# A change to a kernel

A Trainium2 kernel in raw Bass. Each change is traced through the code before it is run; then its result is given, and at the end why.

## The inputs

From the reference program:

~~~python
kernel_name = 'mk_adj_preln_d4_adj_r2_91ec05'
~~~

The reference program's inputs, by name, type and shape:

~~~text
x: float32 [4096, 128]
adj: float32 [4096, 4096]
L0_gnn_W: float32 [128, 128]
L0_gnn_b: float32 [128]
L1_gnn_weight: float32 [128, 128]
L1_gnn_bias: float32 [128]
L2_gnn_W: float32 [128, 128]
L2_gnn_b: float32 [128]
L3_gnn_weights: float32 [128, 128]
~~~

## The kernel

This version passes the check below. Parts that the changes do not touch are left out, as marked.

~~~python
import concourse.bass as bass
from concourse import mybir
from contextlib import ExitStack
FP32 = mybir.dt.float32
FP32R = mybir.dt.float32r
ALU = mybir.AluOpType
ACT = mybir.ActivationFunctionType
N = 4096
F = 128
P = 128
LAYERS = 4
SLAB = 512
SLABS = N // SLAB
TILES = SLAB // P
CHUNKS = N // SLAB
UNIT = 2 * SLAB
LAST = CHUNKS - 1
RING = 7
SPLIT = 4
RING_PER_SLAB = 2 * LAST
UNITS_PER_SLAB = 2 * CHUNKS
LN_EPS = 1e-5
TINY = 1e-15
TINY2 = TINY * TINY
MAXNORM = 1.0 - 1e-5
CLIP = 1.0 - 1e-7
ATANH_MAX = 6.1030338227611125
SERIES_BELOW = 0.25
SERIES = [1.0 / 11, 1.0 / 9, 1.0 / 7, 1.0 / 5, 1.0 / 3]
STEPS_AT = {0: ["stats"], 1: ["sum"], 2: ["turn_deg"], 3: ["deg1", "ln"], 5: ["rows"], 7: ["h", "scale", "own", "own"],
            8: ["turn_h"], 9: ["hT", "own_rows"], 10: ["times_w", "evac"], 11: ["s_next"]}
def first_pass(i):
# ... lines 33 to 35 left out
    steps, pos, own, turn = [], 0, 0, 0
    while pos <= 11 or below or late or above:
# ... lines 38 to 53 left out
        elif mine:
            steps.append(("below", mine.pop(0)))
        turn = 1 - turn
        pos += 1
    return steps
FIRST_PASS = [first_pass(i) for i in range(SLABS + 1)]
def ring_order():
    units = [u for steps in FIRST_PASS for name, u in steps if name in ("below", "above")]
    for i in range(SLABS - 3, -1, -1):
        units += [(i, c, h) for c in range(LAST - 1, i, -1) for h in range(2)]
    return units
def split_order():
    units = [u for steps in FIRST_PASS for name, u in steps if name in ("below", "own")]
    for i in range(SLABS - 2, -1, -1):
        units += [(i, c, h) for c in range(LAST, i, -1) for h in range(2)]
    return units
RING0 = ring_order()
SPLIT0 = split_order()
PASS1_RING = 2 * (6 * (SLABS - 1) + LAST)
PASS1_SPLIT = 2 * (SLABS * (SLABS - 1) // 2 + SLABS)
EVACS0 = 2 * SLABS - 1
ABOVE = [u for u in RING0[:PASS1_RING] if u[1] > u[0]]
AT = dict(turn_o=1, x=4, ln=6, h=8, turn_h=7, hT=10, times_w=9, s_next=12)
AT_HYP = dict(turn_o=1, relu=4, post1=5, post2=7, tanh=8, x=9, ln=11, h=12, turn_h=11, hT=14, times_w=13, s_next=15)
AT_HYP0 = dict(turn_o=1, relu=4, post1=4, post2=5, tanh=6, x=6, ln=7, h=8, turn_h=7, hT=9, times_w=9, s_next=11)
GROUPS = [(6, 2), (4, 2), (2, 2), (1, 1), (0, 1)]
PASS2 = len(SPLIT0) - PASS1_SPLIT
POST0 = dict(turn_o=0, x=3, ln=5, h=6, turn_h=5, hT=7, times_w=6, s_next=8)
POST0_LAST = dict(turn_o=1, x=4, ln=5, h=6, turn_h=5, hT=7, times_w=6, s_next=8)
HYP_PAIR = [9, 12, 14, 15, 17, 19]
HYP_ONE = [13, 15, 16, 17, 18, 19]
HYP_LAST = [8, 9, 10, 11, 12, 13]
def schedule():
    at = {}
    for n in range(SLABS):
        base, steps = (7 * n, POST0) if n < SLABS - 1 else (PASS2, POST0_LAST)
        for name, off in steps.items():
            at.setdefault(base + off, []).append((name, n))
    for q, (slab, width) in enumerate(GROUPS):
        n = LAST - slab
        base, offs = (7 * n, HYP_PAIR if width == 2 else HYP_ONE) if slab else (PASS2, HYP_LAST)
        for k, off in enumerate(offs):
            at.setdefault(base + off, []).append((f"hyp{k + 1}", q))
    return at
SCHEDULE = schedule()
def split_index(layer, slab, u):
    return layer * SLABS * UNITS_PER_SLAB + slab * UNITS_PER_SLAB + u
def ring_laps(layer, slab):
    return len(RING0) // RING + (layer - 1) * SLABS * RING_PER_SLAB // RING + slab * (RING_PER_SLAB // RING)
def evac_index(layer, slab):
    return EVACS0 + (layer - 1) * SLABS + slab
def slab0_chunks(layer):
    return list(range(LAST, -1, -1)) if layer == 1 else list(range(CHUNKS))
def place(layer, slab):
    return LAST - slab if layer == 1 else slab
def build(nc, adj, adj_rows, x_in, w_in, bias_in, out):
    ctx = ExitStack()
    with ctx:
        def sb(name, shape, dt=FP32):
            return ctx.enter_context(nc.sbuf_tensor(name, shape, dt))
        def pb(name, shape):
            return ctx.enter_context(nc.psum_tensor(name, shape, FP32))
        def sem(name):
            return ctx.enter_context(nc.semaphore(name))
        raw = sb("raw", [P, RING, UNIT])
        res = sb("res", [P, SLABS, 2 * UNIT])
        diag0 = sb("diag0", [P, 2 * UNIT])
        diag1 = sb("diag1", [P, 2 * UNIT])
        diag = [diag0, diag1]
        hi = sb("hi", [P, SPLIT, UNIT], FP32R)
        lo = sb("lo", [P, SPLIT, UNIT], FP32R)
        x = sb("x", [P, N // P, F])
        s_next = sb("s_next", [P, N // P, F])
        s_hi = sb("s_hi", [P, N // P, F], FP32R)
        s_lo = sb("s_lo", [P, N // P, F], FP32R)
        w = sb("w", [P, LAYERS, F])
        bias = sb("bias", [P, 3, F])
        hyp_b = sb("hyp_b", [P, 1, F])
        o_sb = sb("o_sb", [P, SLAB])
        h = sb("h", [P, TILES, F])
        hT = sb("hT", [P, SLAB])
        above = sb("above", [P, 2, TILES, CHUNKS])
        above_sum = sb("above_sum", [P, TILES])
# ... lines 137 to 142 left out
        deg1 = sb("deg1", [P, TILES])
        minus_half = sb("minus_half", [P, TILES])
        half = sb("half", [P, 2, 2 * TILES])
        stats = sb("stats", [P, TILES, 6])
        mv = sb("mv", [P, TILES, 2])
        var_eps = sb("var_eps", [P, TILES])
        rstd = sb("rstd", [P, TILES])
        ln_scale = sb("ln_scale", [P, TILES])
        ln_bias = sb("ln_bias", [P, TILES])
        spare = sb("spare", [P, 1])
        junk_a = diag1[:, 0:UNIT].rearrange("p (t f) -> p t f", f=F)
        junk_v = diag1[:, UNIT:2 * UNIT].rearrange("p (t f) -> p t f", f=F)
        sq = sb("sq", [P, 2, 2 * TILES])
        nrm = sb("nrm", [P, 2, 2 * TILES])
        hyp = sb("hyp", [P, 32, 2 * TILES])
        bstat = sb("bstat", [P, 16])
        acc = [pb(f"acc{b}", [P, SLAB]) for b in range(2)]
        row_ps = [pb(f"row_ps{b}", [P, SLAB]) for b in range(2)]
        deg_ps = pb("deg_ps", [P, TILES])
        o_ps = pb("o_ps", [P, TILES, P])
        h_ps = pb("h_ps", [P, SLAB])
        m_ps = pb("m_ps", [P, TILES, F])
        raw_landed = [sem(f"raw_landed{n}") for n in range(RING)]
        res_landed = sem("res_landed")
        diag_landed = sem("diag_landed")
# ... lines 168 to 175 left out
        s_hi_ready = sem("s_hi_ready")
# ... lines 177 to 188 left out
        post_tanh = sem("post_tanh")
        x_ready = sem("x_ready")
        stats_ready = sem("stats_ready")
        mv_ready = sem("mv_ready")
        var_ready = sem("var_ready")
        rstd_ready = sem("rstd_ready")
        scale_ready = sem("scale_ready")
        ln_ready = sem("ln_ready")
        h_ready = sem("h_ready")
        h_turned = sem("h_turned")
        hT_ready = sem("hT_ready")
        m_ready = sem("m_ready")
        hyp_sq = sem("hyp_sq")
        hyp_step = sem("hyp_step")
        hyp_to_pool = sem("hyp_to_pool")
        hyp_pow = sem("hyp_pow")
        hyp_to_act = sem("hyp_to_act")
        hyp_act = sem("hyp_act")
        m_copied = sem("m_copied")
        hyp_done = sem("hyp_done")
        bias_step = sem("bias_step")
        bias_pow = sem("bias_pow")
        bias_tanh = sem("bias_tanh")
        HYP_TO_ACT = 3 * len(GROUPS)
        HYP_TO_POOL = 2 * len(GROUPS)
        LINKS = {0: 1, 1: 6, 2: 1, 3: 0}
        def rows(t, slab, k=None):
            return t[:, bass.ds(slab * TILES, TILES), :] if k is None else t[:, bass.ds(slab * TILES + k, 1), :]
        def d_of(slab, k=None):
            return scale_d[:, bass.ds(slab * TILES, TILES)] if k is None else scale_d[:, bass.ds(slab * TILES + k, 1)]
        def source0(unit):
            i, c, hh = unit
            if c == LAST:
                return res[:, i, hh * UNIT:(hh + 1) * UNIT], res_landed, 16 * (i + 1)
            if c == i:
                return diag[i % 2][:, hh * UNIT:(hh + 1) * UNIT], diag_landed, 16 * (i + 1)
            n = RING0.index(unit) if c < i else len(RING0) - 1 - RING0[::-1].index(unit)
            return raw[:, n % RING, :], raw_landed[n % RING], 16 * (n // RING + 1)
        def source(layer, slab, u, chunks):
            c, hh = chunks[u // 2], u % 2
            if c == LAST:
                return res[:, bass.ds(slab, 1), hh * UNIT:(hh + 1) * UNIT], None, None
            r = u - (2 if LAST in chunks[:u // 2] else 0)
            return raw[:, r % RING:r % RING + 1, :], raw_landed[r % RING], (ring_laps(layer, slab) + r // RING + 1) * 16
        def slabs_of(eng, layer, body):
            body(layer, 0, slab0_chunks(layer))
            with eng.Fori(0, (SLABS - 2) // 2) as it:
                body(layer, it * 2 + 1, list(range(CHUNKS)), 1)
                body(layer, it * 2 + 2, list(range(CHUNKS)), 0)
            body(layer, SLABS - 1, list(range(CHUNKS)))
        def table(layer, slab):
            first = isinstance(slab, int) and slab == 0
            if layer == (2 if first else 1):
                return AT_HYP0 if first else AT_HYP
            return AT
        block = ctx.enter_context(nc.Block())
        @block.sync
        def _(sp):
            def load_unit(slot, row, user, used, landed, adj=adj):
                if user is not None:
                    sp.wait_ge(user, used)
                sp.dma_start(raw[:, slot, :], adj[bass.ds(row, P), :]).then_inc(landed, 16)
            def row_of(i, c, hh):
                return ((i * CHUNKS + c) * 2 + hh) * P
            def user_of(n):
                if n < PASS1_RING and RING0[n] in ABOVE:
                    return above_ready, ABOVE.index(RING0[n]) + 1
                return lo_ready, SPLIT0.index(RING0[n]) + 1
            def load0(n):
                user, used = user_of(n - RING) if n >= RING else (None, None)
                above = n < PASS1_RING and RING0[n] in ABOVE
                load_unit(n % RING, row_of(*RING0[n]), user, used, raw_landed[n % RING], adj_rows if above else adj)
# ... lines 261 to 279 left out
            def body(layer, slab, chunks, parity=None):
                skip = 2 if layer == 1 else 0
                first = isinstance(slab, int) and slab == 0
                for r, (c, hh) in enumerate((c, hh) for c in chunks if c != LAST for hh in range(2)):
                    if r >= RING:
                        u = r - RING + (skip if first else 0)
                        user, used = lo_ready, split_index(layer, slab, u) + 1
                    elif first and layer == 1:
                        user, used = user_of(len(RING0) - RING + r)
                    else:
                        user, used = lo_ready, split_index(layer, slab, r + RING + skip) - UNITS_PER_SLAB + 1
                    load_unit(r % RING, slab * (CHUNKS * 2 * P) + (c * 2 + hh) * P, user, used, raw_landed[r % RING])
            for layer in range(1, LAYERS):
                slabs_of(sp, layer, body)
        @block.scalar
        def _(act):
            def split_hi(src, landed, value, g, slot):
                if landed is not None:
                    act.wait_ge(landed, value)
                if not isinstance(g, int) or g >= SPLIT:
                    act.wait_ge(unit_used, g - SPLIT + 1)
                nc.scalar.copy(hi[:, slot:slot + 1, :] if len(src.shape) == 3 else hi[:, slot, :], src).then_inc(hi_ready, 1)
            def free_acc(units, bank, dst):
                act.wait_ge(unit_used, units)
                nc.scalar.copy(dst, acc[bank][:]).then_inc(acc_free, 1)
            def squares(src, kind, at):
                for k in range(TILES):
                    last = nc.scalar.activation(junk_a[:, kind * TILES + k, :], src[:, k:k + 1, :], ACT.Square,
                                                accum_out=sq[:, kind, at + k:at + k + 1])
                return last
            def h_step(p, slab):
                act.wait_ge(ln_ready, p + 1)
                if not isinstance(p, int) or p >= 1:
                    act.wait_ge(h_turned, p)
                for k in range(TILES):
                    last = nc.scalar.activation(h[:, k:k + 1, :], rows(x, slab, k), ACT.Relu,
                                                bias=ln_bias[:, k:k + 1], scale=ln_scale[:, k:k + 1])
                last.then_inc(h_ready, 1)
            def hT_step(p):
                act.wait_ge(h_turned, p + 1)
                if not isinstance(p, int) or p >= 1:
                    act.wait_ge(m_ready, p)
                nc.scalar.copy(hT[:], h_ps[:]).then_inc(hT_ready, 1)
            def s_next_step(p, slab, seen):
                act.wait_ge(m_ready, p + 1)
                if seen is not None:
                    act.wait_ge(s_lo_ready, seen)
                nc.scalar.copy(rows(s_next, slab), m_ps[:]).then_inc(m_copied, 1)
            def split_s(layer, slab):
                m = layer * SLABS + place(layer, slab)
                if layer == 1:
                    act.wait_ge(hyp_done, place(layer, slab) + 1)
                else:
                    act.wait_ge(m_copied, m + 1)
                nc.scalar.copy(rows(s_hi, slab), rows(s_next, slab)).then_inc(s_hi_ready, 1)
            def after(n, slab, at, table, layer):
                p = n + SLABS
                if at == table.get("relu"):
                    q = n - SLABS
                    act.wait_ge(o_turned, n + 1)
                    act.wait_ge(h_turned, p)
                    act.wait_ge(hyp_pow, HYP_TO_POOL + q)
                    nc.scalar.activation(h[:], o_ps[:], ACT.Relu).then_inc(relu_ready, 1)
                    squares(o_ps, 0, 0)
                    act.wait_ge(relu_ready, 2 * q + 1)
                    squares(h, 1, 0).then_inc(relu_ready, 1)
                if at == table.get("tanh"):
                    act.wait_ge(hyp_to_act, HYP_TO_ACT + n - SLABS + 1)
                    nc.scalar.activation(hyp[:, 2, 0:TILES], hyp[:, 1, 0:TILES], ACT.Tanh).then_inc(post_tanh, 1)
                if at == table["h"]:
                    h_step(p, slab)
                if at == table["hT"]:
                    hT_step(p)
                if at == table["s_next"]:
                    s_next_step(p, slab, layer * SLABS)
            def scheduled(t):
                for name, n in SCHEDULE.get(t, []):
                    if name[:3] != "hyp":
                        p, slab = n + SLABS, LAST - n
                        half_at = next(slab - s0 for s0, width in GROUPS if s0 <= slab < s0 + width) * TILES
                        q = next(q for q, (s0, width) in enumerate(GROUPS) if s0 <= slab < s0 + width)
                    else:
                        q = n
                        w4 = GROUPS[q][1] * TILES
                        V = lambda i: hyp[:, i, 0:w4]
                    if name == "h":
                        h_step(p, slab)
                        if q >= 1:
                            act.wait_ge(hyp_to_pool, 2 * q - 1)
                        act.wait_ge(h_ready, p + 1)
                        squares(h, 0, half_at).then_inc(hyp_sq, 1)
                    if name == "hT":
                        hT_step(p)
                    if name == "s_next":
                        s_next_step(p, slab, SLABS)
                        act.wait_ge(m_copied, p + 1)
                        squares(rows(s_next, slab), 1, half_at).then_inc(hyp_sq, 1)
                    if name == "hyp2":
                        act.wait_ge(hyp_to_act, 3 * q + 1)
                        nc.scalar.activation(V(1), V(0), ACT.Ln, bias=1.0)
                        nc.scalar.activation(V(2), V(0), ACT.Ln, bias=1.0, scale=-1.0).then_inc(hyp_act, 1)
                    if name == "hyp3":
                        act.wait_ge(hyp_to_act, 3 * q + 2)
                        nc.scalar.activation(V(8), V(7), ACT.Tanh).then_inc(hyp_act, 1)
                    if name == "hyp5":
                        act.wait_ge(hyp_pow, 2 * q + 2)
                        nc.scalar.activation(V(20), V(18), ACT.Ln, bias=1.0)
                        nc.scalar.activation(V(21), V(16), ACT.Ln).then_inc(hyp_act, 1)
                    if name == "hyp6":
                        act.wait_ge(hyp_to_act, 3 * q + 3)
                        for k in range(w4):
                            sk = rows(s_next, GROUPS[q][0], k)
                            last = nc.scalar.activation(sk, sk, ACT.Copy, scale=hyp[:, 24, k:k + 1])
                        last.then_inc(hyp_act, 1)
            act.wait_ge(pool_consts, 2)
            nc.scalar.copy(ident_r[:], ident[:])
            nc.scalar.mul(mean_r[:], ones[:], 1.0 / P).then_inc(act_consts, 1)
            act.wait_ge(consts_landed, 48)
            nc.scalar.activation(junk_a[:, 0, :], bias[:, 1, :], ACT.Square, accum_out=bstat[:, 0:1]).then_inc(bias_step, 1)
            act.wait_ge(bias_step, 3)
            nc.scalar.activation(bstat[:, 4:5], bstat[:, 3:4], ACT.Tanh).then_inc(bias_tanh, 1)
            def split0(g):
                src, landed, value = source0(SPLIT0[g])
                split_hi(src, landed, value, g, g % SPLIT)
# ... lines 404 to 460 left out
            def send(n, slab):
                act.wait_ge(x_ready, n + 1)
                act.dma_start(out[:, bass.ds(slab * TILES, TILES), :], rows(x, slab)).then_inc(out_landed, 16)
            for layer in range(1, LAYERS):
                slabs_of(act, layer, body)
# ... lines 466 to 471 left out
        def _(dve):
            steps = {}
            def link(s, ins, base=0):
                steps[s.name] = steps.get(s.name, 0) + 1
                ins.then_inc(s, 1)
                dve.wait_ge(s, base + steps[s.name])
            def split_lo(src, g, slot):
                dve.wait_ge(hi_ready, g + 1)
                flat = len(src.shape) == 2
                hs = hi[:, slot, :] if flat else hi[:, slot:slot + 1, :]
                ls = lo[:, slot, :] if flat else lo[:, slot:slot + 1, :]
                last = nc.vector.tensor_tensor(ls, src, hs.bitcast(FP32), ALU.subtract)
                last.then_inc(lo_ready, 1)
                return last
            def x_step(n, slab, layer):
                src = layer - 1
                base = (n - src * SLABS) * LINKS[src]
                if src != 1:
                    steps[post_step[src].name] = 0
                dve.wait_ge(o_turned, n + 1)
                xs = rows(x, slab)
                if src in (0, 2):
                    dve.wait_ge(h_turned, n + SLABS)
                    if src == 0 and n >= 1:
                        dve.wait_ge(hyp_sq, 2 * n - 1)
                    for k in range(TILES):
                        last = nc.vector.scalar_tensor_tensor(h[:, k:k + 1, :], o_ps[:, k:k + 1, :], d_of(slab, k),
                                                              bias[:, src:src + 1, :], ALU.mult, ALU.add)
                    link(post_step[src], last, base)
                    if src == 0:
                        last = nc.vector.scalar_tensor_tensor(xs, h[:], 0.0, xs, ALU.max, ALU.add)
                    else:
                        last = nc.vector.tensor_tensor(xs, h[:], xs, ALU.add)
                if src == 3:
                    last = nc.vector.scalar_tensor_tensor(xs, o_ps[:], 0.0, xs, ALU.max, ALU.add)
                if src == 1:
                    q = n - SLABS
                    st = post_step[1]
                    g, vn, rv, out_scale = (hyp[:, r, 0:TILES] for r in (6, 1, 8, 11))
                    dve.wait_ge(post_tanh, q + 1)
                    steps[st.name] = 4
                    link(st, nc.vector.scalar_tensor_tensor(hyp[:, 9, 0:TILES], hyp[:, 2, 0:TILES], MAXNORM, rv,
                                                            ALU.min, ALU.mult), base)
                    link(st, nc.vector.tensor_tensor(out_scale, hyp[:, 9, 0:TILES], g, ALU.mult), base)
                    for k in range(TILES):
                        xk = rows(x, slab, k)
                        last = nc.vector.scalar_tensor_tensor(xk, h[:, k:k + 1, :], hyp[:, 11, k:k + 1], xk,
                                                              ALU.mult, ALU.add)
                last.then_inc(x_ready, 1)
                assert steps[post_step[src].name] == LINKS[src], steps
            def carry_wait():
                nc.vector.memset(spare[:], 0.0)
            def post1_step(n):
                dve.wait_ge(relu_ready, 2 * (n - SLABS) + 2)
                nc.vector.tensor_scalar(sq[:, :, 0:TILES], sq[:, :, 0:TILES], TINY2, None,
                                        ALU.max).then_inc(hyp_to_pool, 1)
            def post2_step(n):
                q, st = n - SLABS, post_step[1]
                base = q * LINKS[1]
                steps[st.name] = 0
                un, rn = nrm[:, 0, 0:TILES], nrm[:, 1, 0:TILES]
                iu, g, v, vn, rv = (hyp[:, r, 0:TILES] for r in (4, 6, 7, 1, 8))
                dve.wait_ge(hyp_pow, HYP_TO_POOL + q + 1)
                link(st, nc.vector.reciprocal(iu, un), base)
                link(st, nc.vector.scalar_tensor_tensor(g, un, ATANH_MAX, iu, ALU.min, ALU.mult), base)
                link(st, nc.vector.tensor_tensor(v, g, rn, ALU.mult), base)
                nc.vector.tensor_scalar(vn, v, TINY, None, ALU.max).then_inc(hyp_to_act, 1)
                dve.wait_ge(hyp_to_act, HYP_TO_ACT + q + 1)
                link(st, nc.vector.reciprocal(rv, vn), base)
            def stats_step(p, slab, xr):
                if xr is not None:
                    dve.wait_ge(x_ready, xr)
                    carry_wait()
                for k in range(TILES):
                    last = nc.vector.bn_stats(stats[:, k, :], rows(x, slab, k))
                last.then_inc(stats_ready, 1)
                dve.wait_ge(stats_ready, p + 1)
# ... lines 549 to 552 left out
                dve.wait_ge(mv_ready, p + 1)
                nc.vector.tensor_scalar(var_eps[:], mv[:, :, 1], LN_EPS, None, ALU.add).then_inc(var_ready, 1)
            def ln_step(p, slab, layer):
                dve.wait_ge(rstd_ready, p + 1)
                if not isinstance(p, int) or p >= 1:
                    dve.wait_ge(h_ready, p)
                if layer == 2:
                    nc.vector.tensor_tensor(ln_scale[:], rstd[:], d_of(slab), ALU.mult).then_inc(scale_ready, 1)
                else:
                    nc.vector.tensor_copy(ln_scale[:], rstd[:]).then_inc(scale_ready, 1)
                dve.wait_ge(scale_ready, p + 1)
                nc.vector.scalar_tensor_tensor(ln_bias[:], mv[:, :, 0], -1.0, ln_scale[:], ALU.mult,
                                               ALU.mult).then_inc(ln_ready, 1)
            done = {"steps": 0, "seen": 0}
            def do(ins):
                ins.then_inc(hyp_step, 1)
                done["steps"] += 1
                return done["steps"]
            def needs(step):
                if step > done["seen"]:
                    dve.wait_ge(hyp_step, step)
                    done["seen"] = step
            def tt(o, a, b, op, need=0):
                needs(need)
                return do(nc.vector.tensor_tensor(o, a, b, op))
            def ts(o, a, s1, op0, need=0, s2=None, op1=None):
                needs(need)
                return do(nc.vector.tensor_scalar(o, a, s1, s2, op0, *([] if op1 is None else [op1])))
            def stt(o, a, s, b, op0, op1, need=0):
                needs(need)
                return do(nc.vector.scalar_tensor_tensor(o, a, s, b, op0, op1))
            def hyper(q, step):
                slab, width = GROUPS[q]
                w4 = width * TILES
                V = lambda i: hyp[:, i, 0:w4]
                h_norm, m_norm = nrm[:, 0, 0:w4], nrm[:, 1, 0:w4]
                if step == 1:
                    dve.wait_ge(hyp_sq, 2 * (LAST - slab) + 2)
                    for k in range(w4):
                        last = nc.vector.scalar_tensor_tensor(junk_v[:, k, :], rows(s_next, slab, k), 1.0, hyp_b[:],
                                                              ALU.mult, ALU.mult, accum_out=hyp[:, 3, k:k + 1])
                    do(last)
                    nc.vector.tensor_scalar(hyp[:, 4:6, 0:w4], sq[:, :, 0:w4], TINY2, None,
                                            ALU.max).then_inc(hyp_to_pool, 1)
                if step == 2:
                    dve.wait_ge(hyp_pow, 2 * q + 1)
                    nc.vector.tensor_scalar(V(0), h_norm, CLIP, None, ALU.min).then_inc(hyp_to_act, 1)
                    a = ts(V(12), V(4), SERIES[0], ALU.mult)
                    do(nc.vector.reciprocal(hyp[:, 9:11, 0:w4], nrm[:, :, 0:w4]))
                    for coef in SERIES[1:]:
                        a = stt(V(12), V(12), coef, V(4), ALU.add, ALU.mult, need=a)
                    ts(V(11), V(12), 1.0, ALU.add, need=a)
                if step == 3:
                    needs(done["steps"])
                    dve.wait_ge(hyp_act, 4 * q + 1)
                    a = tt(V(13), V(1), V(2), ALU.subtract)
                    a = stt(V(14), V(13), 0.5, V(9), ALU.mult, ALU.mult, need=a)
                    a = tt(V(12), V(11), V(14), ALU.subtract, need=a)
                    a = stt(V(12), h_norm, SERIES_BELOW, V(12), ALU.is_lt, ALU.mult, need=a)
                    a = tt(V(13), V(12), V(14), ALU.add, need=a)
                    needs(a)
                    nc.vector.tensor_tensor(V(7), V(13), m_norm, ALU.mult).then_inc(hyp_to_act, 1)
                if step == 4:
# ... lines 616 to 636 left out
                    b = tt(V(29), V(27), V(15), ALU.mult, need=b)
                    a = tt(V(30), V(29), V(28), ALU.add, need=b)
                    needs(a)
                    nc.vector.tensor_scalar(V(17), V(30), TINY2, None, ALU.max).then_inc(hyp_to_pool, 1)
                    dve.wait_ge(hyp_to_pool, 2 * q + 2)
                    a = ts(V(12), V(17), SERIES[0], ALU.mult)
                    for coef in SERIES[1:]:
                        a = stt(V(12), V(12), coef, V(17), ALU.add, ALU.mult, need=a)
                    ts(V(11), V(12), 1.0, ALU.add, need=a)
                if step == 5:
                    needs(done["steps"])
                    dve.wait_ge(hyp_pow, 2 * q + 2)
                    c = do(nc.vector.reciprocal(V(19), V(18)))
                    dve.wait_ge(hyp_act, 4 * q + 3)
                    a = stt(V(22), V(21), -0.5, V(20), ALU.mult, ALU.add)
                    a = stt(V(23), V(22), ATANH_MAX, V(19), ALU.min, ALU.mult, need=a)
                    b = tt(V(12), V(11), V(23), ALU.subtract, need=a)
                    b = stt(V(13), V(18), SERIES_BELOW, V(12), ALU.is_lt, ALU.mult, need=b)
                    b = tt(V(22), V(13), V(23), ALU.add, need=b)
                    tt(V(25), V(22), V(15), ALU.mult, need=b)
                    nc.vector.tensor_tensor(V(24), V(22), V(14), ALU.mult).then_inc(hyp_to_act, 1)
                if step == 6:
                    needs(done["steps"])
                    dve.wait_ge(hyp_act, 4 * q + 4)
                    for k in range(w4):
                        sk = rows(s_next, slab, k)
                        last = nc.vector.scalar_tensor_tensor(sk, hyp_b[:], hyp[:, 25, k:k + 1], sk, ALU.mult, ALU.add)
                        if k % TILES == TILES - 1:
                            last.then_inc(hyp_done, 1)
            def scheduled(t):
                for name, n in SCHEDULE.get(t, []):
                    if name == "x":
                        x_step(n, LAST - n, 1)
                        stats_step(n + SLABS, LAST - n, n + 1)
                    if name == "ln":
                        ln_step(n + SLABS, LAST - n, 1)
                    if name[:3] == "hyp":
                        hyper(n, int(name[3]))
            def after(n, slab, at, table, layer):
                p = n + SLABS
                if at == table.get("post1"):
                    post1_step(n)
                if at == table.get("post2"):
                    post2_step(n)
                if at == table["x"]:
                    x_step(n, slab, layer)
                    if layer < LAYERS:
                        stats_step(p, slab, n + 1)
                if layer < LAYERS and at == table["ln"]:
                    ln_step(p, slab, layer)
            def split_s(layer, slab):
                m = layer * SLABS + place(layer, slab)
                dve.wait_ge(s_hi_ready, m + 1)
                nc.vector.tensor_tensor(rows(s_lo, slab), rows(s_next, slab), rows(s_hi, slab).bitcast(FP32),
                                        ALU.subtract).then_inc(s_lo_ready, 1)
            nc.vector.memset(half[:], 0.5)
            nc.vector.memset(minus_half[:], -0.5).then_inc(dve_consts, 1)
            dve.wait_ge(bias_step, 1)
            nc.vector.tensor_scalar(bstat[:, 1:2], bstat[:, 0:1], TINY2, None, ALU.max).then_inc(bias_step, 1)
            dve.wait_ge(bias_pow, 1)
            nc.vector.tensor_scalar(bstat[:, 3:4], bstat[:, 2:3], 1.0, None, ALU.mult).then_inc(bias_step, 1)
# ... lines 698 to 706 left out
            nc.vector.scalar_tensor_tensor(junk_v[:, 0, :], hyp_b[:, 0, :], 1.0, hyp_b[:, 0, :], ALU.mult, ALU.mult,
                                           accum_out=bstat[:, 8:9]).then_inc(bias_step, 1)
            dve.wait_ge(bias_step, 8)
            nc.vector.tensor_scalar(bstat[:, 9:10], bstat[:, 8:9], -1.0, 1.0, ALU.mult, ALU.add).then_inc(bias_step, 1)
            dve.wait_ge(bias_step, 9)
            dve.wait_ge(consts_landed, 48)
            stats_step(0, 0, None)
            ln_step(0, 0, 0)
            def add_rows(src, landed, value, fresh=False, final=False):
                dve.wait_ge(landed, value)
                a, b = src[:, 0:SLAB], src[:, SLAB:UNIT]
                if fresh:
                    link(row_step, nc.vector.tensor_tensor(row_part[:], a, b, ALU.add))
                    return
                link(row_step, nc.vector.tensor_tensor(row_part[:], row_part[:], a, ALU.add))
                last = nc.vector.tensor_tensor(row_part[:], row_part[:], b, ALU.add)
                if final:
                    last.then_inc(rows_summed, 1)
                else:
                    link(row_step, last)
            def split0(g):
                src, _, _ = source0(SPLIT0[g])
                split_lo(src, g, g % SPLIT)
            for i in range(SLABS + 1):
                for name, unit in FIRST_PASS[i]:
# ... lines 732 to 751 left out
                    if name == "sum":
                        k = i - 1
                        if k >= 1:
                            below = [SPLIT0.index(u) for n, u in FIRST_PASS[k] if n == "below"]
                            dve.wait_ge(unit_used, max(below) + 1)
                            nc.vector.tensor_tensor(row_part[:], row_part[:], row_ps[k % 2][:],
                                                    ALU.add).then_inc(rows_summed, 1)
                        if k < LAST - 1:
                            dve.wait_ge(above_ready, sum(2 * (LAST - 1 - j) for j in range(k + 1)))
                            nc.vector.tensor_reduce(above_sum[:], above[:, k % 2, :, k + 1:LAST], mybir.AxisListType.X,
                                                    ALU.add).then_inc(above_summed, 1)
                    if name == "deg1":
                        dve.wait_ge(deg_ready, i)
                        if i - 1 < LAST - 1:
                            dve.wait_ge(above_summed, i)
                            nc.vector.scalar_tensor_tensor(deg1[:], deg_ps[:], 1.0, above_sum[:], ALU.add,
                                                           ALU.add).then_inc(deg1_ready, 1)
                        else:
                            nc.vector.tensor_scalar(deg1[:], deg_ps[:], 1.0, None, ALU.add).then_inc(deg1_ready, 1)
            def second_unit(gg):
                split0(gg)
                for e in range(SLABS, EVACS0 - 1):
                    slab = SLABS - 2 - (e - SLABS)
                    end = PASS1_SPLIT + (LAST - slab) * (SLABS - slab)
                    if gg == end + SPLIT - 2:
                        join(e, slab, end)
            def join(e, slab, units):
                dve.wait_ge(unit_used, units)
                part = rows(s_next, slab).rearrange("p t f -> p (t f)")
                nc.vector.tensor_tensor(part, part, acc[e % 2][:], ALU.add).then_inc(acc_free, 1)
            dve.wait_ge(acc_free, SLABS)
            for u in range(PASS2):
# ... lines 784 to 804 left out
        def _(pe):
            def contract(bank, c, hh, slot, first, last_unit, g, rows_to=None, rowsum=None):
# ... lines 807 to 819 left out
                return last
            def turn_o(n, slab, own, src):
                pe.wait_ge(x_ready, n) if not isinstance(n, int) or n >= 1 else None
                for k in range(TILES):
                    last = nc.tensor.matmul(o_ps[:, k, :], src(k), ident[:], is_transpose=True, start=k == 0,
                                            stop=(not own) and k == TILES - 1)
                if own:
                    flat = o_ps[:].rearrange("p t f -> p (t f)")
                    nc.tensor.matmul(flat, ident_r[:], rows(s_hi, slab).rearrange("p t f -> p (t f)"), start=False, stop=False)
                    last = nc.tensor.matmul(flat, ident_r[:], rows(s_lo, slab).rearrange("p t f -> p (t f)"), start=False, stop=True)
                last.then_inc(o_turned, 1)
            def turn_h(p):
                pe.wait_ge(h_ready, p + 1)
                if not isinstance(p, int) or p >= 1:
                    pe.wait_ge(hT_ready, p)
                for k in range(TILES):
                    last = nc.tensor.matmul(h_ps[:, k * P:(k + 1) * P], h[:, k, :], ident[:], is_transpose=True,
                                            start=k == 0, stop=k == TILES - 1)
                last.then_inc(h_turned, 1)
            def times_w(p, layer):
                pe.wait_ge(hT_ready, p + 1)
                if not isinstance(p, int) or p >= 1:
                    pe.wait_ge(m_copied, p)
                for k in range(TILES):
                    last = nc.tensor.matmul(m_ps[:, k, :], hT[:, k * P:(k + 1) * P], w[:, layer, :],
                                            start=k == 0, stop=k == TILES - 1)
                last.then_inc(m_ready, 1)
            def after(n, slab, at, table, layer):
                if at == table["turn_o"]:
                    pe.wait_ge(acc_free, EVACS0 - SLABS + n + 1)
                    turn_o(n, slab, layer == 3, lambda k: o_sb[:, k * P:(k + 1) * P])
                if layer < LAYERS and at == table["turn_h"]:
                    turn_h(n + SLABS)
                if layer < LAYERS and at == table["times_w"]:
                    times_w(n + SLABS, layer)
            def scheduled(t):
                for name, n in SCHEDULE.get(t, []):
                    slab = LAST - n
                    if name == "turn_o":
                        pe.wait_ge(acc_free, SLABS + n)
                        turn_o(n, slab, True, lambda k: s_next[:, slab * TILES + k, :])
                    if name == "turn_h":
                        turn_h(n + SLABS)
                    if name == "times_w":
                        times_w(n + SLABS, 1)
# ... lines 865 to 895 left out
            def second_unit(gg):
                i, c, hh = SPLIT0[gg]
                e = SLABS + (SLABS - 2 - i)
                if c == LAST and hh == 0:
                    pe.wait_ge(acc_free, e - 1)
                end = c == i + 1 and hh == 1
                contract(e % 2, c, hh, gg % SPLIT, c == LAST and hh == 0, end, gg)
# ... lines 903 to 926 left out
        def _(pool):
            nc.gpsimd.memset(ones[:], 1.0).then_inc(pool_consts, 1)
            pool.wait_ge(pool_consts, 1)
            nc.gpsimd.affine_select(out=ident[:], in_=ones[:], compare_op=ALU.is_equal, fill=0.0, base=0,
                                    pattern=[[-1, P]], channel_multiplier=1).then_inc(pool_consts, 1)
            pool.wait_ge(dve_consts, 1)
            pool.wait_ge(bias_step, 2)
            nc.gpsimd.tensor_tensor(bstat[:, 2:3], bstat[:, 1:2], half[:, 0, 0:1], ALU.pow).then_inc(bias_pow, 1)
            def d_step(i):
                pool.wait_ge(deg1_ready, i + 1)
                nc.gpsimd.tensor_tensor(d_of(i), deg1[:], minus_half[:], ALU.pow).then_inc(d_ready, 1)
            def rstd_step(p):
                pool.wait_ge(var_ready, p + 1)
                nc.gpsimd.tensor_tensor(rstd[:], var_eps[:], minus_half[:], ALU.pow).then_inc(rstd_ready, 1)
            rstd_step(0)
            for i in range(SLABS):
# ... lines 943 to 947 left out
            for t in sorted(SCHEDULE):
                for name, n in SCHEDULE[t]:
                    if name == "x":
                        rstd_step(n + SLABS)
                    if name == "hyp1":
                        w4 = GROUPS[n][1] * TILES
                        pool.wait_ge(hyp_to_pool, 2 * n + 1)
                        nc.gpsimd.tensor_tensor(nrm[:, :, 0:w4], hyp[:, 4:6, 0:w4], half[:, :, 0:w4],
                                                ALU.pow).then_inc(hyp_pow, 1)
                    if name == "hyp4":
                        w4 = GROUPS[n][1] * TILES
                        pool.wait_ge(hyp_to_pool, 2 * n + 2)
                        nc.gpsimd.tensor_tensor(hyp[:, 18, 0:w4], hyp[:, 17, 0:w4], half[:, 0, 0:w4],
                                                ALU.pow).then_inc(hyp_pow, 1)
            with pool.Fori(0, SLABS) as it:
                pool.wait_ge(hyp_to_pool, it + HYP_TO_POOL + 1)
                nc.gpsimd.tensor_tensor(nrm[:, :, 0:TILES], sq[:, :, 0:TILES], half[:, :, 0:TILES],
                                        ALU.pow).then_inc(hyp_pow, 1)
                rstd_step(it + 2 * SLABS)
            with pool.Fori(0, SLABS) as it:
                rstd_step(it + 3 * SLABS)
def kernel(x, adj, L0_gnn_W, L0_gnn_b, L1_gnn_weight, L1_gnn_bias, L2_gnn_W, L2_gnn_b, L3_gnn_weights):
    import numpy as np
    import concourse.bacc as bacc
    from concourse.bass_utils import run_bass_kernel_spmd
    a = np.asarray(adj).reshape(SLABS, SLAB, CHUNKS, 2, 2, P).transpose(0, 2, 3, 5, 4, 1)
    b = np.asarray(adj).reshape(SLABS, 2, 2, P, CHUNKS, SLAB).transpose(0, 4, 1, 3, 2, 5)
    arrays = {
        "adj_units": np.ascontiguousarray(a).reshape(SLABS * CHUNKS * 2 * P, UNIT),
# ... lines 977 to 985 left out
    aps = [nc.dram_tensor(k, v.shape, FP32, kind="ExternalInput").ap() for k, v in arrays.items()]
    out = nc.dram_tensor("out_rows", (P, N // P, F), FP32, kind="ExternalOutput").ap()
# ... lines 988 to 992 left out
~~~

## The check

Each version is built for the chip and then run in the instruction-level simulator with its race detector on. The run must end, and the outputs must be finite and agree with the reference within bounds. A version can fail by a data race, a semaphore race, a deadlock, NaN or inf, wrong values, a read of memory that it has not written, or a refusal by the build. The simulator fills memory that was never written with NaN and refuses most reads of bytes that still belong to an earlier tile.

## Change 1, to the kernel above

~~~diff
--- before.py
+++ after.py
@@ -76,24 +76,22 @@
 AT = dict(turn_o=1, x=4, ln=6, h=8, turn_h=7, hT=10, times_w=9, s_next=12)
 AT_HYP = dict(turn_o=1, relu=4, post1=5, post2=7, tanh=8, x=9, ln=11, h=12, turn_h=11, hT=14, times_w=13, s_next=15)
 AT_HYP0 = dict(turn_o=1, relu=4, post1=4, post2=5, tanh=6, x=6, ln=7, h=8, turn_h=7, hT=9, times_w=9, s_next=11)
-GROUPS = [(6, 2), (4, 2), (2, 2), (1, 1), (0, 1)]
+GROUPS = [(6, 2), (4, 2), (2, 2), (0, 2)]
 PASS2 = len(SPLIT0) - PASS1_SPLIT
-POST0 = dict(turn_o=0, x=3, ln=5, h=6, turn_h=5, hT=7, times_w=6, s_next=8)
-POST0_LAST = dict(turn_o=1, x=4, ln=5, h=6, turn_h=5, hT=7, times_w=6, s_next=8)
-HYP_PAIR = [9, 12, 14, 15, 17, 19]
-HYP_ONE = [13, 15, 16, 17, 18, 19]
-HYP_LAST = [8, 9, 10, 11, 12, 13]
+POST0_FROM = [0, 5, 10, 15, 22, 31, 44, PASS2]
+POST0 = dict(turn_o=0, x=4, ln=6, h=9, turn_h=8, hT=12, times_w=11, s_next=15)
+POST0_LAST = dict(turn_o=1, x=3, ln=4, h=5, turn_h=4, hT=6, times_w=5, s_next=7)
+HYP_FROM = [20, 34, 48, PASS2 + 7]
+HYP = dict(hyp1=0, hyp2=2, logs=5, hyp3=5, tanh=8, hyp4=8, logs_sum=10, hyp5=10, times_m=13, hyp6=13)
+HYP_LAST = dict(hyp1=0, hyp2=1, logs=1, hyp3=2, tanh=2, hyp4=2, logs_sum=3, hyp5=3, times_m=4, hyp6=4)
 def schedule():
     at = {}
-    for n in range(SLABS):
-        base, steps = (7 * n, POST0) if n < SLABS - 1 else (PASS2, POST0_LAST)
-        for name, off in steps.items():
+    for n, base in enumerate(POST0_FROM):
+        for name, off in (POST0 if n < SLABS - 1 else POST0_LAST).items():
             at.setdefault(base + off, []).append((name, n))
-    for q, (slab, width) in enumerate(GROUPS):
-        n = LAST - slab
-        base, offs = (7 * n, HYP_PAIR if width == 2 else HYP_ONE) if slab else (PASS2, HYP_LAST)
-        for k, off in enumerate(offs):
-            at.setdefault(base + off, []).append((f"hyp{k + 1}", q))
+    for q, base in enumerate(HYP_FROM):
+        for name, off in (HYP if q < len(GROUPS) - 1 else HYP_LAST).items():
+            at.setdefault(base + off, []).append((name, q))
     return at
 SCHEDULE = schedule()
 def split_index(layer, slab, u):
@@ -120,6 +118,7 @@
         diag0 = sb("diag0", [P, 2 * UNIT])
         diag1 = sb("diag1", [P, 2 * UNIT])
         diag = [diag0, diag1]
+        scaled = diag0[:, 0:SLAB].rearrange("p (t f) -> p t f", f=F)
         hi = sb("hi", [P, SPLIT, UNIT], FP32R)
         lo = sb("lo", [P, SPLIT, UNIT], FP32R)
         x = sb("x", [P, N // P, F])
@@ -152,7 +151,7 @@
         spare = sb("spare", [P, 1])
         junk_a = diag1[:, 0:UNIT].rearrange("p (t f) -> p t f", f=F)
         junk_v = diag1[:, UNIT:2 * UNIT].rearrange("p (t f) -> p t f", f=F)
-        sq = sb("sq", [P, 2, 2 * TILES])
+        sq = sb("sq", [P, 2, 2, 2 * TILES])
         nrm = sb("nrm", [P, 2, 2 * TILES])
         hyp = sb("hyp", [P, 32, 2 * TILES])
         bstat = sb("bstat", [P, 16])
@@ -198,7 +197,8 @@
         h_turned = sem("h_turned")
         hT_ready = sem("hT_ready")
         m_ready = sem("m_ready")
-        hyp_sq = sem("hyp_sq")
+        h_squared = sem("h_squared")
+        m_squared = sem("m_squared")
         hyp_step = sem("hyp_step")
         hyp_to_pool = sem("hyp_to_pool")
         hyp_pow = sem("hyp_pow")
@@ -302,10 +302,10 @@
             def free_acc(units, bank, dst):
                 act.wait_ge(unit_used, units)
                 nc.scalar.copy(dst, acc[bank][:]).then_inc(acc_free, 1)
-            def squares(src, kind, at):
+            def squares(src, kind, at, group=0):
                 for k in range(TILES):
                     last = nc.scalar.activation(junk_a[:, kind * TILES + k, :], src[:, k:k + 1, :], ACT.Square,
-                                                accum_out=sq[:, kind, at + k:at + k + 1])
+                                                accum_out=sq[:, group, kind, at + k:at + k + 1])
                 return last
             def h_step(p, slab):
                 act.wait_ge(ln_ready, p + 1)
@@ -354,7 +354,7 @@
                     s_next_step(p, slab, layer * SLABS)
             def scheduled(t):
                 for name, n in SCHEDULE.get(t, []):
-                    if name[:3] != "hyp":
+                    if name in POST0:
                         p, slab = n + SLABS, LAST - n
                         half_at = next(slab - s0 for s0, width in GROUPS if s0 <= slab < s0 + width) * TILES
                         q = next(q for q, (s0, width) in enumerate(GROUPS) if s0 <= slab < s0 + width)
@@ -364,28 +364,28 @@
                         V = lambda i: hyp[:, i, 0:w4]
                     if name == "h":
                         h_step(p, slab)
-                        if q >= 1:
-                            act.wait_ge(hyp_to_pool, 2 * q - 1)
+                        if q >= 2:
+                            act.wait_ge(hyp_to_pool, 2 * q - 3)
                         act.wait_ge(h_ready, p + 1)
-                        squares(h, 0, half_at).then_inc(hyp_sq, 1)
+                        squares(h, 0, half_at, q % 2).then_inc(h_squared, 1)
                     if name == "hT":
                         hT_step(p)
                     if name == "s_next":
                         s_next_step(p, slab, SLABS)
                         act.wait_ge(m_copied, p + 1)
-                        squares(rows(s_next, slab), 1, half_at).then_inc(hyp_sq, 1)
-                    if name == "hyp2":
+                        squares(rows(s_next, slab), 1, half_at, q % 2).then_inc(m_squared, 1)
+                    if name == "logs":
                         act.wait_ge(hyp_to_act, 3 * q + 1)
                         nc.scalar.activation(V(1), V(0), ACT.Ln, bias=1.0)
                         nc.scalar.activation(V(2), V(0), ACT.Ln, bias=1.0, scale=-1.0).then_inc(hyp_act, 1)
-                    if name == "hyp3":
+                    if name == "tanh":
                         act.wait_ge(hyp_to_act, 3 * q + 2)
                         nc.scalar.activation(V(8), V(7), ACT.Tanh).then_inc(hyp_act, 1)
-                    if name == "hyp5":
+                    if name == "logs_sum":
                         act.wait_ge(hyp_pow, 2 * q + 2)
                         nc.scalar.activation(V(20), V(18), ACT.Ln, bias=1.0)
                         nc.scalar.activation(V(21), V(16), ACT.Ln).then_inc(hyp_act, 1)
-                    if name == "hyp6":
+                    if name == "times_m":
                         act.wait_ge(hyp_to_act, 3 * q + 3)
                         for k in range(w4):
                             sk = rows(s_next, GROUPS[q][0], k)
@@ -491,17 +491,14 @@
                 dve.wait_ge(o_turned, n + 1)
                 xs = rows(x, slab)
                 if src in (0, 2):
-                    dve.wait_ge(h_turned, n + SLABS)
-                    if src == 0 and n >= 1:
-                        dve.wait_ge(hyp_sq, 2 * n - 1)
                     for k in range(TILES):
-                        last = nc.vector.scalar_tensor_tensor(h[:, k:k + 1, :], o_ps[:, k:k + 1, :], d_of(slab, k),
+                        last = nc.vector.scalar_tensor_tensor(scaled[:, k:k + 1, :], o_ps[:, k:k + 1, :], d_of(slab, k),
                                                               bias[:, src:src + 1, :], ALU.mult, ALU.add)
                     link(post_step[src], last, base)
                     if src == 0:
-                        last = nc.vector.scalar_tensor_tensor(xs, h[:], 0.0, xs, ALU.max, ALU.add)
+                        last = nc.vector.scalar_tensor_tensor(xs, scaled, 0.0, xs, ALU.max, ALU.add)
                     else:
-                        last = nc.vector.tensor_tensor(xs, h[:], xs, ALU.add)
+                        last = nc.vector.tensor_tensor(xs, scaled, xs, ALU.add)
                 if src == 3:
                     last = nc.vector.scalar_tensor_tensor(xs, o_ps[:], 0.0, xs, ALU.max, ALU.add)
                 if src == 1:
@@ -523,7 +520,7 @@
                 nc.vector.memset(spare[:], 0.0)
             def post1_step(n):
                 dve.wait_ge(relu_ready, 2 * (n - SLABS) + 2)
-                nc.vector.tensor_scalar(sq[:, :, 0:TILES], sq[:, :, 0:TILES], TINY2, None,
+                nc.vector.tensor_scalar(sq[:, 0, :, 0:TILES], sq[:, 0, :, 0:TILES], TINY2, None,
                                         ALU.max).then_inc(hyp_to_pool, 1)
             def post2_step(n):
                 q, st = n - SLABS, post_step[1]
@@ -587,12 +584,13 @@
                 V = lambda i: hyp[:, i, 0:w4]
                 h_norm, m_norm = nrm[:, 0, 0:w4], nrm[:, 1, 0:w4]
                 if step == 1:
-                    dve.wait_ge(hyp_sq, 2 * (LAST - slab) + 2)
+                    dve.wait_ge(h_squared, LAST - slab + 1)
+                    dve.wait_ge(m_squared, LAST - slab + 1)
                     for k in range(w4):
                         last = nc.vector.scalar_tensor_tensor(junk_v[:, k, :], rows(s_next, slab, k), 1.0, hyp_b[:],
                                                               ALU.mult, ALU.mult, accum_out=hyp[:, 3, k:k + 1])
                     do(last)
-                    nc.vector.tensor_scalar(hyp[:, 4:6, 0:w4], sq[:, :, 0:w4], TINY2, None,
+                    nc.vector.tensor_scalar(hyp[:, 4:6, 0:w4], sq[:, q % 2, :, 0:w4], TINY2, None,
                                             ALU.max).then_inc(hyp_to_pool, 1)
                 if step == 2:
                     dve.wait_ge(hyp_pow, 2 * q + 1)
@@ -961,7 +959,7 @@
                                                 ALU.pow).then_inc(hyp_pow, 1)
             with pool.Fori(0, SLABS) as it:
                 pool.wait_ge(hyp_to_pool, it + HYP_TO_POOL + 1)
-                nc.gpsimd.tensor_tensor(nrm[:, :, 0:TILES], sq[:, :, 0:TILES], half[:, :, 0:TILES],
+                nc.gpsimd.tensor_tensor(nrm[:, :, 0:TILES], sq[:, 0, :, 0:TILES], half[:, :, 0:TILES],
                                         ALU.pow).then_inc(hyp_pow, 1)
                 rstd_step(it + 2 * SLABS)
             with pool.Fori(0, SLABS) as it:
~~~

### Trace

1. Hunks in order.
 - `GROUPS` becomes four pairs; `POST0_FROM`, `HYP_FROM`, `HYP` and `HYP_LAST` replace fixed offsets.
 - `scaled` is a view of `diag0[:, 0:SLAB]`.
 - `sq` grows to [P,2,2,8].
 - `hyp_sq` splits into `h_squared` and `m_squared`.
 - `squares` takes a group index. ACT names become `logs`, `tanh`, `logs_sum`, `times_m`.
 - The ACT wait becomes `2 * q - 3` for q >= 2.
 - `x_step` writes `scaled` instead of `h` and loses its `h_turned` and `hyp_sq` waits.
 - `post1_step`, `hyper(1)` and the Pool loop index the new `sq`.

2. Ticks. PASS2 = 2·(1+…+7) = 56. By n = 0..7:
 - turn_o 0,5,10,15,22,31,44,57
 - x 4,9,14,19,26,35,48,59
 - ln 6,11,16,21,28,37,50,60
 - turn_h 8,13,18,23,30,39,52,60
 - h 9,14,19,24,31,40,53,61
 - times_w 11,16,21,26,33,42,55,61
 - hT 12,17,22,27,34,43,56,62
 - s_next 15,20,25,30,37,46,59,63

 The hyp1 ticks are 20,34,48,63 and the hyp6 ticks 33,47,61,67. Groups never interleave, so the running counts `4 * q + 1` and `3 * q + 1` keep their meaning.

3. Does turn_o wait on a join that cannot come? DVE joins when `gg == end + SPLIT - 2`, at ticks 4,8,14,22,32,44 for n = 1..6. PE at 31 waits for `acc_free` 13, given by DVE at 32. DVE then needs the hi split of unit 32, for which ACT waits for 29 used units of the pass; PE has issued units through at least 29 by then, which makes 30. DVE has no scheduled step at 31, and x5 comes at 35. ACT at 31 does h4, needing `ln_ready` 13 (tick 28) and `h_turned` 12 (PE 23). There is no cycle. For n=6 both are at 44, and DVE's x6 comes later at 48. The slab 0 join is left out; PE's tick 57 is unchanged there, while DVE's x moves from 60 to 59.

4. The other one-tick lags: PE turn_h at 30 waits for ACT h at 31, and PE times_w at 11 waits for ACT hT at 12. ACT needs unit 12's slot, nine units used, which PE has passed. ACT hT at 12 needs `h_turned` from PE tick 8, itself needing h at 9. These fit inside the four split slots.

5. Single buffers. turn_o n waits for `x_ready` n: 5 after 4, 15 after 14, 57 after 48. times_w waits for `m_copied`: 16 after 15, 21 after 20, 61 after 59. turn_h waits for `hT_ready`: 13 after 12, 60 after 56. stats n+1 follows ln n on DVE (9 after 6, 26 after 21, 59 after 50), so `var_eps` is rewritten only after `rstd_ready` was waited for. `ln_scale` is guarded by `dve.wait_ge(h_ready, p)`. All close.

6. `sq` parity. q=2 writes half 0 after `hyp_to_pool` >= 1, which is hyp1 of q=0 (tick 20; first writer tick 31). q=3 writes half 1 after >= 3, hyp1 of q=1 (34; writer 53). The tensor_scalar that reads `sq` carries that increment, so the read has ended. hyp1 waits for both counts at 2,4,6,8; m_squared 2 comes from ACT at 20, whose m_ready 10 comes from PE 16. In layer 1, `squares(o_ps, 0, 0)` waits for `hyp_pow` 8 or more. HYP_TO_POOL = 8 equals two increments for each of four groups, so group 0 is free by then.

7. Names. `if name in POST0` rejects `tanh`, `logs` and `times_m`, which take the q branch with `V` defined. DVE uses `name[:3] == "hyp"`; hyp1 to hyp6 are all present. ACT at 25 runs s_next 2 then logs 0, matching DVE hyp3 at 25. tanh at 28, logs_sum at 30 and times_m at 33 give hyp_act 2,3,4. At 48 both Pool and DVE see x6 before hyp1, since POST0 is inserted first. For the last group, ticks 63..67 run in dependency order.

8. Is `scaled` free? diag0 carries diagonals 0,2,4,6; unit (7,7) uses `res`. `source0` returns diag only for c == i, and SPLIT0 beyond the first pass has c > i. ACT's reads come before `hi_ready`, which DVE waits for in `split_lo`. x_step 0 also needs `o_turned` 1, which follows `pe.wait_ge(acc_free, SLABS)`. Left-out first-pass readers cannot be checked. The read of `scaled` follows `link(post_step...)`, and its next write follows the `x_ready` wait in `stats_step`.

9. What else did `h_turned` n+8 protect? ACT's h_step of the preceding layer reads `rows(x, slab)`. For n=0, slab 7, that is p=7. PE passes `h_ready` 8 in turn_h(7) before it issues turn_o 0, so `o_turned` covers it. For n=16, h_step p=16 must be over; PE waited for `h_ready` 17 well earlier. `h` itself is no longer written there.

10. `hyp_done` with a pair at the end. hyp6 of q=3 increments after k=3 (slab 0) and k=7 (slab 1), giving 7 and 8. `split_s(1, 1)` waits for `place` 6 + 1 = 7, so the count can be met while slab 1 is still being written. Formerly 7 belonged to slab 1. Does anything else order this read? The call site (body, partly left out) is not visible. `slab0_chunks(1)` runs 7..0, and `place` numbers the splits in that order. If each split goes with its chunk, slab 1 comes near unit 12 of layer 1, after hi slots whose `unit_used` wait needs layer-1 contractions. Those need `s_lo_ready` of slab 7, which DVE would issue after hyp6 of the last group. The DVE queue is strict FIFO, so slab 1 would be finished.

11. Testing that again with earlier pairs: for slab 7 the wait is 1, while the first increment is slab 6's. ACT's times_m of the last group waits for DVE's hyp5, queued after hyp6 of group 0, so this is covered. Slab 1 lacks that cover and relies on the unit chain. Without the call site it stays a possible race.

12. Space per partition: printed large tensors total 220416 bytes: raw 28672, res 65536, diag 16384, hi and lo 32768, the four [P,32,128] 65536, w/bias/hyp_b 4096, o_sb/h/hT 6144, above and hyp 1280. Small ones come to about 564 with the larger `sq`. The left-out ones named elsewhere (ident, ident_r, ones, mean_r, row_part, scale_d) are probably 4224. The sum is near 225204 against 229376 active; growth is 64 bytes.

13. Operands: `sq[:, q % 2, :, 0:w4]` is [P,2,8], matching `hyp[:, 4:6, 0:w4]`. `scaled` is [P,4,128] like `xs`. Pool touches only SBUF. All are legal.

14. Weighing: no certain fault appears. The riskiest access is ACT's read of slab 1's `s_next` against hyp6's last four writes, ordered by the layer-1 `unit_used` chain rather than by `hyp_done`. The new `scaled` bytes are closed by `dve.wait_ge(hi_ready, g + 1)` and `dve.wait_ge(o_turned, n + 1)`. The forecast is a pass, with a data race as the leading alternative.

Verdict before the run: it passes the check (chance of passing: 75 in 100).

### Result

The version failed with a data race.

~~~text
RaceCondition: Single-core race (core 0)
READ(s_next) without proper synchronization with prior op WRITE(s_next) which is DVE instruction #694, but this READ is only synchronized with DVE instructions through #693.
Prior Instruction I-4905 : DVE TensorScalarPtr out=[dt.float32@s_next_set+1536:[[4096, 128], [1, 128]]] in=[dt.float32@hyp_b_set:[[128, 128], [1, 128]], dt.float32@hyp_set+204:[[256, 128], [1, 1]], dt.float32@s_next_set+1536:[[4096, 128], [1, 128]]] op0=AluOpType.mult reverse0=False op1=AluOpType.add reverse1=False apply_transpose=False is_tensor_scalar_addr=False is_scalar_tensor_tensor=True is_tensor_tensor_scan=False negate_second_output=False 
Current Instruction I-2343 : ACT TensorCopy wait:S[hyp_done]>=5 out=[dt.float32r@s_hi_set+1536:[[4096, 128], [1, 512]]] in=[dt.float32@s_next_set+1536:[[4096, 128], [1, 512]]]  update:S[s_hi_ready]++1
~~~

## Trying a fix

The DVE write at `s_next` element 1536 is tile 12, the first of slab 3, so `k` is 4 in `hyp6` of group (2, 2). Groups 0 and 1 give four increments of `hyp_done`; slab 2 gives the fifth (DVE #693) and slab 3 the sixth. ACT's `split_s(1, 3)` waits for `place` 4 + 1 = 5. Step 10 found this mismatch only for slab 1. Before, this `hyp6` ran at tick 54 and later ACT waits on `hyp_to_act` covered slab 3. `HYP_FROM` 48 plus `hyp6=13` moves it to 61; the split likely precedes the next such wait, at 64. The increments must follow `place`, higher slab first. Reordering the DVE loop supplies that for every pair, slab 1 included, without changing counts.

~~~diff
--- before.py
+++ after.py
@@ -657,5 +657,5 @@
                     needs(done["steps"])
                     dve.wait_ge(hyp_act, 4 * q + 4)
-                    for k in range(w4):
+                    for k in [*range(TILES, w4), *range(TILES)]:
                         sk = rows(s_next, slab, k)
                         last = nc.vector.scalar_tensor_tensor(sk, hyp_b[:], hyp[:, 25, k:k + 1], sk, ALU.mult, ALU.add)
~~~

Each pair now finishes tiles 4 to 7, increments, then tiles 0 to 3, so slabs 7 down to 0 give counts 1 to 8, exactly `place + 1`. The tiles are independent and all inputs are covered by `needs` and `hyp_act`. A single-slab group would give an empty first range. No wait, total or byte is added, so no new deadlock comes from the patch. The remaining risk is a later fault in left-out code that the first race hid. Chance of passing: 82 in 100.

The patched version passed the check.

The run confirms that descending order within each pair removes the race; the patched version was not run on a chip. It cures the fault: every count of `hyp_done` now stands for the slab its reader names, with no added wait. It gives up nothing: the lower slab's reader waits for the pair's second increment, as it did before the patch. The tick of the split is a guess at left-out lines. "The increments must follow `place`" is too strong: waiting for the count of the pair's end could also order the read.

## Why change 1 failed

The rule is in the code: `place` counts slabs downward, and a wait for at least a count admits its reader at that count, whichever slab raised it. In the passing kernel ACT's "hyp2" of group 3, at tick 57, waited for `hyp_to_act` 10, which DVE raises after that hyp6. That this was the protection is likely, since the split's call site is not printed.

On a chip, which the Trainium skill says runs engines in parallel with only semaphores between them, ACT can round rows lacking the bias term. `s_lo` subtracts whatever `s_hi` holds, so the size of the error is not known.

The trace in hindsight. Step 11 let the earlier pairs go: "times_m of the last group waits for DVE's hyp5". That assumes the splits come after that step. Of the earlier pairs it tried only slab 7, never slab 3. Step 14 then called slab 1's read the riskiest access, where the run failed on slab 3's.

If the left-out body takes one unit a tick from 56, slab 3's chunk falls near unit 8, tick 64. The last group's `times_m` is at 67 and its `logs` at 64, while hyp6 of group 2 is at 61. `unit_used` reaches back `SPLIT` = 4 units, to about tick 60, before that write. Step 10's claim that slab 7's `s_lo_ready` follows the last hyp6 had no line behind it either. Comparing hyp6's old 54 with its new 61 would have shown the lost slack.

The slab 1 mismatch was real in the counts. The patched version does not have it, because k=7 now gives 7.

Step 12 compared its sum with 229376 active bytes. The Trainium skill's SBUF page gives about 208 KiB usable, which the partly estimated sum exceeds, yet the build went through.

To carry over. When a schedule change moves producer steps later, check for each wait on a shared counter that the increment which can satisfy it comes after every write its reader needs, or that something else orders the two. Recheck any pair whose order rested on another wait happening to lie in between.
